# A change to a kernel

A Trainium2 kernel in raw Bass for eight cores. Each change is traced through the code before it is run; then its result is given, and at the end why.

## The inputs

From the reference program:

~~~python
kernel_name = 'mk_vit_tower_d1_tok_img768_r4_8f8e4e'
~~~

The reference program's inputs, by name, type and shape, before any split over the cores:

~~~text
x: float32 [64, 3, 224, 224]
L0_tok_W: float32 [192, 768]
L0_tok_b: float32 [192]
L0_attn_qkv_w: float32 [576, 192]
L0_attn_proj_w: float32 [192, 192]
L0_attn_proj_b: float32 [192]
L0_attn_rpe_w: float32 [16, 8]
L0_ffn_w_fc_sh: float32 [192, 192]
L0_ffn_w_proj_sh: float32 [192, 192]
L0_ffn_w1: float32 [8, 192, 192]
L0_ffn_w2: float32 [8, 192, 192]
L0_ffn_router_w: float32 [8, 192]
L0_ffn_balance_bias: float32 [8]
~~~

## The kernel

This version passes the check below. Parts that the changes do not touch are left out, as marked.

~~~python
import numpy as np
import concourse.bass as bass
from concourse import mybir
from concourse.alu_op_type import AluOpType as ALU
from contextlib import ExitStack
CORES = 8
IMAGES, CHANNELS, SIDE = 64, 3, 224
GRID = 14
PATCH = SIDE // GRID
TOKENS = GRID * GRID
C = 192
HEADS = 12
HD = C // HEADS
EXPERTS = 8
EPS = 1e-5
PAIRS = IMAGES // 2 // CORES
HALF = TOKENS // 2
TILES = 4
PT = 2 * TOKENS
# ... lines 20 to 25 left out
NEAR = 3
VD = C + HEADS * NEAR
HID = (EXPERTS + 1) * C
HT = (HID + 127) // 128
RT = EXPERTS * C // 128
SHARED = HT - RT
SHARED_ORDER = [*reversed(range(RT, HT))]
LAST_ROWS = HID - 128 * (HT - 1)
UNITS = 2 * HEADS // 2
OGROUPS = 2 * GROUPS
PROB_BUFS, HID_BUFS = 4, 8
# ... lines 37 to 46 stand in the diff
SLOTS = PAIRS * UNITS + Y_AT + 1
# ... lines 48 to 54 stand in the diff
LOW_CHI, LOW_HD, LOW_EXPERT, LOW_HEAD = range(4)
def buckets():
    alpha, beta, gamma = 1.9, 3.8, 15.2
    at = np.stack(np.meshgrid(np.arange(GRID), np.arange(GRID), indexing="ij"), -1).reshape(-1, 2).astype(np.float64)
    far = np.round(np.sqrt(((at[:, None] - at[None]) ** 2).sum(-1)))
    log = np.minimum(np.round(alpha + np.log(np.maximum(far, 1e-09) / alpha) / np.log(gamma / alpha) * (beta - alpha)), beta)
    b = np.where(far <= alpha, np.round(far).astype(np.int64), log.astype(np.int64))
    return b - b.min()
def window(half, bucket):
    b = buckets()[half * HALF:(half + 1) * HALF]
    cols = np.nonzero((b == bucket).any(0))[0]
    return int(cols.min()), int(cols.max()) + 1
def unit(U):
    return U // UNITS, U % UNITS // (HEADS // 2), U % (HEADS // 2)
def planned(table, S):
    return [(f, n) for f in reversed(range(PAIRS)) for n in table.get(S - UNITS * (f + 1), ())]
def qk_due(S):
    if S in QK_FIRST_AT:
        return [(0, QK_FIRST_AT.index(S) + 1)]
    return [((S - at) // UNITS + 1, g) for g, at in enumerate(QK_AT)
            if (S - at) % UNITS == 0 and 1 <= (S - at) // UNITS + 1 < PAIRS]
def has_short_products(S):
    p, s = divmod(S, UNITS)
    chain = IDLE_FROM <= p <= PAIRS and s in (INV_T_AT, SPREAD_AT, SPREAD_AT + 1, PROJ_AT, X2T_AT, HIDDEN_AT, ROUTE_AT)
    coming = p >= IDLE_FROM and (qk_due(S) or p + 1 < PAIRS and s in (V_AT[0], XT_AT))
    return bool(chain or coming or IDLE_FROM <= p < PAIRS and s == V_AT[1])
# ... lines 81 to 87 stand in the diff
    return sum(not by_vector(g, n) for g in range(f + 1) for n in range(i if g == f else RT))
def hid_at(f, i):
    return (RT * f + i) % HID_BUFS
def vit_kernel(nc, a, out):
    f32 = mybir.dt.float32
    f32r = mybir.dt.float32r
    u32 = mybir.dt.uint32
    ACT = mybir.ActivationFunctionType
    AX = mybir.AxisListType
    ctx = ExitStack()
    with ctx:
        def sb(name, shape, dt=f32):
            return ctx.enter_context(nc.sbuf_tensor(name, shape, dt))
        def sem(name):
            return ctx.enter_context(nc.semaphore(name))
# ... lines 103 to 112 left out
        masks = sb("masks", [HALF, 2, NEAR, TOKENS], mybir.dt.uint8)
        ident = sb("ident", [128, 128])
        selectors = sb("selectors", [SLOT + 2 * HEADS, RT * 128], f32r)
# ... lines 116 to 132 left out
        probs_rows = sb("probs", [128, PROB_BUFS, 2, 2, TOKENS])
        neg_max = sb("neg_max", [HALF, PROB_BUFS, 2, 2])
        prob_sum = sb("prob_sum", [HALF, 2, TILES, HEADS])
        inv_sum = sb("inv_sum", [HALF, TILES, 2, HEADS])
        probs_t = sb("probs_t", [HALF, 2, 2 * TOKENS])
        probs_th = sb("probs_th", [HALF, 2, 2, 2 * TOKENS], f32r)
        probs_tl = sb("probs_tl", [HALF, 2, 2, 2 * TOKENS], f32r)
# ... lines 140 to 154 left out
        probs = probs_rows[0:HALF]
        y = x[:].rearrange("q t k c -> q (t k c)")[0:HALF, 0:TILES * C].rearrange("q (t c) -> q t c", t=TILES)
        diff = v_raw[:, :, C:VD]
        logits_t = high[:].bitcast(f32)[LAST_ROWS:LAST_ROWS + EXPERTS, :]
        comb_t, inv_t = gates_t[0:2 * EXPERTS, :], gates_t[SLOT:SLOT + 2 * HEADS, :]
        expert_sel = selectors[0:2 * EXPERTS, :].rearrange("q (j n) -> q j n", j=RT)
# ... lines 161 to 163 left out
        bank = [ctx.enter_context(nc.psum_tensor(f"bank{i}", [128, 512], f32)) for i in range(8)]
        SCORE, PROBT, OUT, FC, GATE, Y = (0, 1), 2, 3, 4, 5, (6, 7)
        TOK = (FC, GATE)
        w_tok_in, norm_w_in, attn_w_in, masks_raw_in, fc_w_in, late_w_in = (
            sem("w_tok_in"), sem("norm_w_in"), sem("attn_w_in"), sem("masks_raw_in"), sem("fc_w_in"), sem("late_w_in"))
        x_in = [sem(f"x_in_{t}") for t in range(TILES)]
        masks_ready, fc_high_ready, fc_low_ready, selectors_ready = (
            sem("masks_ready"), sem("fc_high_ready"), sem("fc_low_ready"), sem("selectors_ready"))
        warm_in, constants_set = sem("warm_in"), sem("constants_set")
        weights_split, bias_w_ready, bias_w_in = sem("weights_split"), sem("bias_w_ready"), sem("bias_w_in")
        tok_ready, h_raw_in, h_ready, h_pb_ready = sem("tok_ready"), sem("h_raw_in"), sem("h_ready"), sem("h_pb_ready")
        stats_ready, moments_ready, var_ready, rstd_ready, xn_written, xn_ready = (
            [sem(name + which) for which in ("_1", "_2")]
            for name in ("stats_ready", "moments_ready", "var_ready", "rstd_ready", "xn_written", "xn_ready"))
# ... lines 178 to 185 stand in the diff
        inv_half, inv_ready, invt_ready, inv_high_in, inv_in = (
            sem("inv_half"), sem("inv_ready"), sem("invt_ready"), sem("inv_high_in"), sem("inv_in"))
        inv_spread, o_normed = sem("inv_spread"), sem("o_normed")
        proj_ready, h2_ready = sem("proj_ready"), sem("h2_ready")
        x2t_ready, x2t_high_in, x2t_in, logits_in, logits_ready, exp_ready = (
            sem("x2t_ready"), sem("x2t_high_in"), sem("x2t_in"), sem("logits_in"), sem("logits_ready"), sem("exp_ready"))
        routing = sem("routing")
        comb_ready, combt_ready, comb_high_in, combt_in = (
            sem("comb_ready"), sem("combt_ready"), sem("comb_high_in"), sem("combt_in"))
        gated_ready = sem("gated_ready")
        shared_ready, shared_relu, shared_hid = sem("shared_ready"), sem("shared_relu"), sem("shared_hid")
        fc_ready, gate_ready, gate_in, r_ready, squared, hid_by_pool, hid_by_vector, hid_used = (
            sem("fc_ready"), sem("gate_ready"), sem("gate_in"), sem("r_ready"), sem("squared"), sem("hid_by_pool"),
            sem("hid_by_vector"), sem("hid_used"))
        y_ready, y_in, y_stored = sem("y_ready"), sem("y_in"), sem("y_stored")
        fc_raw = hid[:].rearrange("q j t -> q (j t)")[:, 0:2 * HT * 128].rearrange("q (c n) -> q c n", c=2)
        qk_raw = probs_rows[:].rearrange("q a b c t -> q (a b c t)")[:, 0:4 * GROUPS * 128].rearrange("q (c n) -> q c n", c=2)
        SELECTOR_COLS = RT * 128 // 2
        selectors_raw = [t[0:SLOT + 2 * HEADS].rearrange("q t c -> q (t c)")[:, 0:SELECTOR_COLS] for t in (h[:, PAIRS - 2], h[:, PAIRS - 1])]
        masks_raw = [o[0:HALF].rearrange("q g t -> q (g t)")[:, 2 * VD:2 * VD + NEAR * TOKENS],
                     probs_t[:].rearrange("q j t -> q (j t)")[:, 0:NEAR * TOKENS]]
# ... lines 207 to 214 left out
                      (k_far[:], a["k_far"]), (w_vd_in[:, :, 0:C], a["w_v"])]
        mask_loads = [(masks_raw[half], a["masks"][:, half]) for half in range(2)]
        late_loads = [(b_proj[:], a["b_proj"])]
        late_loads += [(selectors_raw[i], a["selectors"][:, i * SELECTOR_COLS:(i + 1) * SELECTOR_COLS]) for i in range(2)]
        late_loads += [(expert_no[:], a["expert_no"]), (w_proj[:], a["w_proj"]), (b_rt[:], a["b_rt"]), (w_out[:], a["w_out"])]
        def plain(ap):
            return ap.bitcast(f32)
# ... lines 222 to 234 stand in the diff
            return (GATE, OUT)[i % 2] if spread_out(f, i) else GATE
        def hidden_done(engine, n):
            f, i = divmod(n, RT)
            if by_vector(f, i):
                engine.wait_ge(hid_by_vector, n + 1 - relus(f, i + 1))
            else:
                engine.wait_ge(hid_by_pool, relus(f, i + 1))
        def hid_buffer_free(engine, f, i):
            g, before = divmod(RT * f + i - HID_BUFS, RT)
            if g >= 0 and before == RT - 1:
                engine.wait_ge(y_ready, 2 * g + 2)
            elif g >= 0:
                engine.wait_ge(hid_used, (RT - 1) * g + before + 1)
# ... lines 248 to 276 left out
        def _(pool):
# ... lines 278 to 282 left out
            for half in range(2):
                pool.tensor_copy(masks[:, half].rearrange("q m t -> q (m t)"), masks_raw[half]).then_inc(masks_ready, 1)
# ... lines 285 to 287 left out
            def token_bias(q, b):
                pool.wait_ge(h_raw_in, 2 * (q - 1) + b + 1)
                pool.wait_ge(norm_w_in, 16 * len(norm_loads))
                tiles = h[:, q, 2 * b:2 * b + 2, :]
                pool.tensor_tensor(tiles, tiles, b_tok[:].to_broadcast([HALF, 2, C]), ALU.add).then_inc(h_ready, 1)
# ... lines 293 to 296 left out
            def v_low(q, b):
                pool.wait_ge(v_high_in, 2 * q + b + 1)
                for e in range(4):
                    at = v[:, 2 * b:2 * b + 2, e::4, :]
                    last = pool.tensor_tensor(
                        at[:, :, :, e * SLOT + HD:(e + 1) * SLOT],
                        v_raw[:, 2 * b:2 * b + 2, 0:C].rearrange("q t (g e d) -> q t g e d", e=4, d=HD)[:, :, :, e, :],
                        plain(at[:, :, :, e * SLOT:e * SLOT + HD]), ALU.subtract)
# ... lines 305 to 318 left out
            def gated_square(f, i):
                if by_vector(f, i):
                    return
                tile = hid[:, hid_at(f, i), :]
                pool.wait_ge(r_ready, relus(f, i + 1))
                pool.tensor_tensor(tile, tile, tile, ALU.mult).then_inc(squared, 1)
                pool.wait_ge(gate_in, RT * f + i + 1)
                pool.wait_ge(squared, relus(f, i + 1))
                pool.tensor_tensor(tile, tile, gate[:, i % 2, :], ALU.mult).then_inc(hid_by_pool, 1)
# ... lines 328 to 334 left out
                    pool.wait_ge(probs_high_ready, U + 1)
                pool.tensor_tensor(probs_tl[:, U % 2, jt, :], probs_t[:, jt, :],
                                   plain(probs_th[:, U % 2, jt, :]), ALU.subtract).then_inc(probs_low_ready, 1)
            inverse_std(0, 0)
            token_bias(1, 0)
            v_low(0, 0)
            token_bias(1, 1)
# ... lines 342 to 356 stand in the diff
                    selectors_rounded(SELECTORS_AT.index(S))
                if S in H_RAW_AT:
                    token_bias(*H_RAW_AT[S])
                if q < PAIRS and s == LN1_AT:
                    inverse_std(0, q)
                if p < PAIRS and s == V_AT[1]:
                    v_low(p, 1)
# ... lines 364 to 373 left out
        def _(act):
            def fc_high(j):
                cols = slice(j * 128, (j + 1) * 128)
                act.wait_ge(fc_w_in, 16)
                nc.scalar.copy(w_fc[:, 0, :, cols], fc_raw[:, :, cols]).then_inc(fc_high_ready, 1)
            def h_raw(q, b):
# ... lines 380 to 382 left out
                nc.scalar.copy(h[:, q, 2 * b:2 * b + 2, :],
                               bank[TOK[b]][0:HALF, 0:2 * C].rearrange("q (t c) -> q t c", t=2)).then_inc(h_raw_in, 1)
            def xt_out(q):
                for c in range(2):
                    act.wait_ge(xt_ready, 2 * q + c + 1)
                    nc.scalar.copy(xt[:, 0, :] if c == 0 else high[:], bank[xt_banks(q)[c]][:, 0:PT]).then_inc(xt_high_in, 1)
            def qk_high(q, g):
                act.wait_ge(qk_ready, 2 * GROUPS * q + 2 * g + 1)
                nc.scalar.copy(q_high[:, g, :], bank[qk_banks(q, g)[0]][:, 0:PT]).then_inc(qk_high_in, 1)
                act.wait_ge(qk_ready, 2 * GROUPS * q + 2 * g + 2)
                nc.scalar.activation(k[:, 0, g, :], bank[qk_banks(q, g)[1]][:, 0:PT], ACT.Identity,
                                     bias=k_far[:, 0:1]).then_inc(qk_high_in, 1)
            def v_out(q, b):
                act.wait_ge(v_ready, 2 * q + b + 1)
                before = UNITS * (q - 1) + UNITS // 2 * (b + 1)
                if q:
                    act.wait_ge(max_ready, 2 * before)
                    act.wait_ge(pv_done, before)
                source = bank[v_bank(q, b)][0:HALF, 0:2 * VD].rearrange("q (t c) -> q t c", t=2)
                nc.scalar.copy(v_raw[:, 2 * b:2 * b + 2, :], source).then_inc(v_raw_in, 1)
                for e in range(4):
# ... lines 404 to 422 stand in the diff
            def probst_out(U, jt):
                act.wait_ge(probst_ready, 2 * U + jt + 1)
                if jt == 0:
                    if U >= 2:
                        act.wait_ge(pv_done, U - 1)
                    nc.scalar.copy(probs_th[:, U % 2, jt, :], bank[PROBT][0:HALF, 0:PT])
                if U >= 1:
                    act.wait_ge(probs_low_ready, 2 * (U - 1) + jt + 1)
                nc.scalar.copy(probs_t[:, jt, :], bank[PROBT][0:HALF, 0:PT]).then_inc(probst_in, 1)
            def o_out(U):
                pair, img, hp = unit(U)
                act.wait_ge(pv_done, U + 1)
                if pair:
                    act.wait_ge(proj_ready, 2 * pair)
                nc.scalar.copy(o[:, hp // 2, img * TOKENS:(img + 1) * TOKENS], bank[OUT][:, 0:TOKENS]).then_inc(o_in, 1)
            def shared_out(f):
                for n in range(SHARED):
                    rows = rows_of(SHARED_ORDER[n])
                    act.wait_ge(shared_ready, SHARED * f + n + 1)
                    if n == 0:
                        nc.scalar.copy(logits_t, bank[chain_banks(f)[0]][LAST_ROWS:LAST_ROWS + EXPERTS, 0:PT]).then_inc(logits_in, 1)
                    nc.scalar.activation(hid[0:rows, HID_BUFS + n, :], bank[chain_banks(f)[n]][0:rows, 0:PT],
                                         ACT.Relu).then_inc(shared_relu, 1)
            def tile_out(f, i):
                if not by_vector(f, i):
                    act.wait_ge(fc_ready, RT * f + i + 1)
                    hid_buffer_free(act, f, i)
                    nc.scalar.activation(hid[:, hid_at(f, i), :], bank[fc_bank(f, i)][:, 0:PT], ACT.Relu).then_inc(r_ready, 1)
                act.wait_ge(gate_ready, RT * f + i + 1)
                if RT * f + i >= 2:
                    hidden_done(act, RT * f + i - 2)
                nc.scalar.copy(gate[:, i % 2, :], bank[gate_bank(f, i)][:, 0:PT]).then_inc(gate_in, 1)
            act.wait_ge(attn_w_in, 16 * len(attn_loads))
            h_raw(1, 0)
            xt_out(0)
# ... lines 458 to 464 stand in the diff
                chain = 0 <= f < PAIRS
                def outputs():
# ... lines 467 to 489 stand in the diff
                if p < PAIRS and s == V_AT[1]:
                    v_out(p, 1)
                if q < PAIRS and s == V_AT[0]:
                    v_out(q, 0)
                if q < PAIRS and s == XT_AT:
                    xt_out(q)
                if chain and s == X2T_AT:
                    for c in range(2):
                        act.wait_ge(x2t_ready, 2 * f + c + 1)
# ... lines 499 to 510 stand in the diff
                    fc_high(S)
                if s == PROJ_AT:
                    outputs()
                if chain and s == GATES_AT:
                    act.wait_ge(combt_ready, f + 1)
                    nc.scalar.copy(high[0:2 * EXPERTS, :], bank[GATE][0:2 * EXPERTS, 0:PT]).then_inc(comb_high_in, 1)
        @block.vector
        def _(dve):
            def value_weights():
                for c in range(2):
                    dve.wait_ge(bias_w_ready, c + 1)
                    nc.vector.tensor_copy(w_vd_in[:, c, C:VD], bank[Y[c]][:, 0:HEADS * NEAR]).then_inc(bias_w_in, 1)
# ... lines 523 to 538 left out
            def normalise_end(which, n, src):
# ... lines 540 to 542 left out
                elif n:
# ... lines 544 to 567 left out
            def qk_low(q, g):
                n = 2 * GROUPS * q + 2 * g
                dve.wait_ge(qk_high_in, n + 1)
                stack(queries[:, g, :], q_high[:, g, :], bank[qk_banks(q, g)[0]][:, 0:PT], LOW_HD).then_inc(qk_in, 1)
                dve.wait_ge(qk_high_in, n + 2)
                dve.wait_ge(qk_in, n + 1)
                nc.vector.scalar_tensor_tensor(out=k[:, 1, g, :], in0=bank[qk_banks(q, g)[1]][:, 0:PT], scalar=k_far[:, 0:1],
# ... lines 575 to 583 stand in the diff
                    for half in range(2):
                        lo, hi = window(half, m)
# ... lines 586 to 598 stand in the diff
                dve.wait_ge(o_in, OGROUPS * f + GROUPS + g + 1)
                nc.vector.tensor_tensor(o[:, g, :], bank[chain_banks(f)[g % 2]][:, 0:PT], o[:, g, :], ALU.mult).then_inc(o_normed, 1)
            def h2_from(f):
                for b in range(2):
                    dve.wait_ge(proj_ready, 2 * f + b + 1)
                    dve.wait_ge(h_pb_ready, f + 1)
                    rows = h[:, f, 2 * b:2 * b + 2, :]
# ... lines 606 to 612 left out
            def route(f):
# ... lines 614 to 638 left out
                then(nc.vector.tensor_reduce(weight_sum[:, 0], kept[:, 1], AX.X, ALU.add))
# ... lines 640 to 642 left out
                for copy in range(2):
                    nc.vector.tensor_tensor(comb[:, :, copy, :], kept[:, 1],
                                            weight_sum[:, 2].unsqueeze(2).to_broadcast([HALF, TILES, EXPERTS]),
                                            ALU.mult).then_inc(comb_ready, 1)
            def gated_square(f, i):
                value, tile = bank[fc_bank(f, i)][:, 0:PT], hid[:, hid_at(f, i), :]
                dve.wait_ge(fc_ready, RT * f + i + 1)
                dve.wait_ge(gate_in, RT * f + i + 1)
                hid_buffer_free(dve, f, i)
                nc.vector.scalar_tensor_tensor(out=tile, in0=value, scalar=0.0, in1=gate[:, i % 2, :],
                                               op0=ALU.max, op1=ALU.mult).then_inc(gated_ready, 1)
                dve.wait_ge(gated_ready, RT * f + i + 1 - relus(f, i + 1))
                nc.vector.tensor_tensor(tile, value, tile, ALU.mult).then_inc(hid_by_vector, 1)
            def y_out(f):
                for b in range(2):
# ... lines 658 to 660 left out
                    nc.vector.tensor_tensor(y[:, 2 * b:2 * b + 2, :],
                                            bank[Y[b]][0:HALF, 0:2 * C].rearrange("q (t c) -> q t c", t=2),
# ... lines 663 to 682 left out
            value_weights()
            xt_stacks(0)
            qk_low(0, 0)
            dve.wait_ge(masks_ready, 2)
            for S in range(SLOTS):
                p, s = divmod(S, UNITS)
                f, q = p - 1, p + 1
# ... lines 690 to 695 stand in the diff
                    for pair, g in qk_due(S):
                        qk_low(pair, g)
                    if chain and s == INV_T_AT:
                        dve.wait_ge(inv_high_in, f + 1)
                        stack(inv_t, high[0:2 * HEADS, :], bank[chain_banks(f)[0]][0:2 * HEADS, 0:PT], LOW_HEAD,
                              2 * HEADS).then_inc(inv_in, 1)
                    if chain and s == SPREAD_AT:
                        o_norm(f, 0)
                        o_norm(f, 1)
                    if chain and s == SPREAD_AT + 1:
                        o_norm(f, 2)
                    if q < PAIRS and s == XT_AT:
# ... lines 708 to 723 stand in the diff
                    stack(comb_t, high[0:2 * EXPERTS, :], bank[GATE][0:2 * EXPERTS, 0:PT], LOW_EXPERT,
                          2 * EXPERTS).then_inc(combt_in, 1)
                if chain and s == INV_AT:
                    dve.wait_ge(probs_ready, 2 * UNITS * (f + 1))
                    nc.vector.reciprocal(inv_sum[:, :, 0, :], prob_sum[:, f % 2]).then_inc(inv_half, 1)
                    dve.wait_ge(inv_half, f + 1)
                    nc.vector.tensor_copy(inv_sum[:, :, 1, :], inv_sum[:, :, 0, :]).then_inc(inv_ready, 1)
# ... lines 731 to 748 left out
        def _(pe):
            def bias_weights():
                pe.wait_ge(weights_split, 3)
                for c in range(2):
                    for kt, kn in ((0, CLO), (1, CHI)):
                        last = nc.tensor.matmul(bank[Y[c]][:, 0:HEADS * NEAR], w_qo[0:kn, kt, c * 128:(c + 1) * 128],
# ... lines 755 to 769 left out
            def patch_products(q, t):
# ... lines 771 to 773 left out
                elif t % 2 == 0 and q:
# ... lines 775 to 778 left out
                                            x[:, t, kt, :], w_tok[:, kt, :], start=kt == 0, stop=kt == KX - 1)
                last.then_inc(tok_ready, 1)
            def x_transposed(q):
                pe.wait_ge(xn_ready[0], q + 1)
                if 1 <= q <= IDLE_FROM:
                    pe.wait_ge(v_high_in, 2 * q)
                transposes(xt_banks(q), xt_ready)
            def qk_products(q, g):
                if 1 <= q <= IDLE_FROM and g == 0:
                    pe.wait_ge(xt_in, 2 * q + 2)
                elif 1 <= q <= IDLE_FROM:
                    pe.wait_ge(v_high_in, 2 * q + 1)
                    pe.wait_ge(qk_in, 2 * GROUPS * q + 2 * g)
                for i in range(2):
                    cols = slice((i * GROUPS + g) * 128, (i * GROUPS + g + 1) * 128)
                    if i and q > 1 and g == 0:
                        pe.wait_ge(exp_ready, q - 1)
                    channels(bank[qk_banks(q, g)[i]][:, 0:PT], lambda part, c: w_qk[:, part, c, cols],
                             lambda n: xt[:, n, :], False).then_inc(qk_ready, 1)
            def v_products(q, b):
                at = bank[v_bank(q, b)]
                if 1 <= q < IDLE_FROM + 1 - b:
                    pe.wait_ge(qk_in, 2 * GROUPS * q + (2 * GROUPS if b else 2))
                for t in (2 * b, 2 * b + 1):
                    last = channels(at[0:HALF, (t % 2) * VD:(t % 2 + 1) * VD], lambda part, c: w_vd[:, part, c],
                                    lambda n: xt[:, n, t * HALF:(t + 1) * HALF], True)
                last.then_inc(v_ready, 1)
# ... lines 806 to 812 stand in the diff
                high_rows = slice(slot * SLOT, slot * SLOT + HD)
                both = slice(slot * SLOT, (slot + 1) * SLOT)
                keys = slice(img * TOKENS, (img + 1) * TOKENS)
                for half in range(2):
                    at = bank[SCORE[e]][0:HALF, half * TOKENS:(half + 1) * TOKENS]
                    rows = slice(img * TOKENS + half * HALF, img * TOKENS + (half + 1) * HALF)
                    nc.tensor.matmul(at, queries[both, g, rows], k[both, 0, g, keys], start=True, stop=False)
                    last = nc.tensor.matmul(at, queries[high_rows, g, rows], k[high_rows, 1, g, keys], start=False, stop=True)
                last.then_inc(scores_ready, 1)
            def probs_transposed(U, jt):
                if jt == 0:
                    pe.wait_ge(probs_ready, 2 * U + 2)
                if U or jt:
                    pe.wait_ge(probst_in, 2 * U + jt)
                else:
                    pe.wait_ge(qk_in, 4)
                for e in range(2):
                    for half in range(2):
                        first = e * TOKENS + half * HALF
                        last = nc.tensor.transpose(bank[PROBT][0:HALF, first:first + HALF],
                                                   probs[:, U % PROB_BUFS, e, half, jt * HALF:(jt + 1) * HALF],
                                                   ident[0:HALF, 0:HALF])
                last.then_inc(probst_ready, 1)
            def values(U):
                pair, img, hp = unit(U)
                pe.wait_ge(probs_low_ready, 2 * U + 2)
                if hp == 0:
                    pe.wait_ge(v_in, 2 * pair + img + 1)
# ... lines 841 to 843 left out
                for i, (e, jt, part) in enumerate(terms):
                    last = nc.tensor.matmul(bank[OUT][:, 0:TOKENS], v[:, 2 * img + jt, 2 * hp + e, :],
                                            part[:, U % 2, jt, e * TOKENS:(e + 1) * TOKENS],
# ... lines 847 to 872 left out
            def first_product(f, at, j, rows):
                return channels(at, lambda part, c: w_fc[:, part, c, j * 128:j * 128 + rows], lambda n: x2t[:, f % 2, n, :], False)
# ... lines 875 to 881 left out
            def logits_transposed(f):
                pe.wait_ge(logits_in, f + 1)
                if f + 1 < IDLE_FROM:
# ... lines 885 to 887 left out
                                            logits_t[:, t * HALF:(t + 1) * HALF],
                                            ident[LAST_ROWS:LAST_ROWS + EXPERTS, LAST_ROWS:LAST_ROWS + EXPERTS],
                                            start=True, stop=True)
                last.then_inc(logits_ready, 1)
            def gates_transposed(f):
                pe.wait_ge(comb_ready, 3 * f + 3)
                if f:
# ... lines 895 to 900 stand in the diff
                last.then_inc(combt_ready, 1)
            def tile_products(f, i):
                if spread_out(f, i) and not spread_out(f, i - 1):
                    pe.wait_ge(o_in, ALL_UNITS // 2)
                    pe.wait_ge(probst_in, 2 * ALL_UNITS)
                before = RT * f + i - (2 if spread_out(f, i - 1) else 1)
                if before >= 0 and by_vector(*divmod(before, RT)):
                    hidden_done(pe, before)
                elif before >= 0:
                    pe.wait_ge(r_ready, relus(before // RT, before % RT + 1))
                first_product(f, bank[fc_bank(f, i)][:, 0:PT], i, 128).then_inc(fc_ready, 1)
                if i == 0:
                    pe.wait_ge(combt_in, f + 1)
                if before >= 0:
                    pe.wait_ge(gate_in, before + 1)
                nc.tensor.matmul(bank[gate_bank(f, i)][:, 0:PT], expert_sel[:, i, :], comb_t, start=True,
                                 stop=True).then_inc(gate_ready, 1)
            def second_product(f, n):
# ... lines 919 to 924 left out
                else:
                    hidden_done(pe, RT * f + j)
                for b in range(2):
                    if n == 0:
                        if f:
                            pe.wait_ge(y_in, 2 * (f - 1) + b + 1)
                        else:
                            pe.wait_ge(qk_in, 2 * GROUPS * (IDLE_FROM + 1))
                        nc.tensor.matmul(bank[Y[b]][0:HALF, 0:2 * C], nothing[:, 0:HALF], nothing, start=True, stop=False)
                    for t in (2 * b, 2 * b + 1):
                        last = nc.tensor.matmul(bank[Y[b]][0:HALF, (t % 2) * C:(t % 2 + 1) * C],
                                                tile[:, t * HALF:(t + 1) * HALF], w_out[0:rows, j, :],
                                                start=False, stop=n == HT - 1 and t % 2 == 1)
                    if n == HT - 1:
# ... lines 939 to 945 stand in the diff
                    return
                for pair, g in qk_due(S):
                    pe.wait_ge(qk_in, 2 * GROUPS * pair + 2 * g + 2)
                if s == INV_T_AT:
                    pe.wait_ge(inv_in, f + 1)
                if s == SPREAD_AT:
                    pe.wait_ge(o_normed, GROUPS * f + 2)
                if s == SPREAD_AT + 1:
                    pe.wait_ge(o_normed, GROUPS * f + 3)
                if p < PAIRS and s == V_AT[1]:
                    pe.wait_ge(v_high_in, 2 * p + 2)
                if s == PROJ_AT:
                    pe.wait_ge(h2_ready, 2 * f + 2)
                if q < PAIRS and s == XT_AT:
                    pe.wait_ge(xt_in, 2 * q + 2)
                if s == X2T_AT:
                    pe.wait_ge(x2t_in, 2 * f + 2)
                if s == HIDDEN_AT:
                    pe.wait_ge(shared_relu, SHARED * f + 2)
                if s == ROUTE_AT:
                    pe.wait_ge(exp_ready, f + 1)
                if q < PAIRS and s == V_AT[0]:
                    pe.wait_ge(v_high_in, 2 * q + 1)
            def short_products(S):
                p, s = divmod(S, UNITS)
# ... lines 971 to 977 stand in the diff
                    if pair:
                        qk_products(pair, g)
                if chain and s == INV_T_AT:
                    inverse_transposed(f)
                if chain and s == SPREAD_AT:
                    spread(f, 0)
                    spread(f, 1)
# ... lines 985 to 1013 left out
            qk_products(0, 0)
            patch_products(1, 3)
            pe.wait_ge(bias_w_in, 3)
            pe.wait_ge(constants_set, 3)
            v_products(0, 0)
            scores(0, 0)
            scores(0, 1)
# ... lines 1021 to 1047 stand in the diff
                    gates_transposed(p - 1)
def lay_out(i):
    f = np.float32
    def two(w):
        return np.ascontiguousarray(np.stack([w[:CLO], np.concatenate([w[CLO:], w[CLO:]])], 1))
    r = {}
    x = i["x"].reshape(CORES * PAIRS, 2, CHANNELS, GRID, PATCH, GRID, PATCH).transpose(0, 2, 4, 6, 1, 3, 5)
# ... lines 1055 to 1084 left out
    b = buckets().reshape(2, HALF, TOKENS)
    r["masks"] = np.ascontiguousarray(np.stack([b == m for m in range(NEAR)], 2).transpose(1, 0, 2, 3).reshape(HALF, 2, -1).astype(f))
    r["ident"] = np.eye(128, dtype=f)
    twice = lambda n: np.tile(np.arange(n), 2)[:, None]
    r["selectors"] = np.zeros((SLOT + 2 * HEADS, RT * 128), f)
    r["selectors"][:2 * EXPERTS] = twice(EXPERTS) == np.arange(RT * 128) // C
# ... lines 1091 to 1096 left out
def kernel(**inputs):
# ... lines 1098 to 1108 left out
    return np.concatenate([got.results[c]["out"].reshape(IMAGES // CORES, TOKENS, C) for c in range(CORES)])
~~~

## The check

Each version is built for the chip and then run in the instruction-level simulator with its race detector on. The run must end, and the outputs must be finite and agree with the reference within bounds. A version can fail by a data race, a semaphore race, a deadlock, NaN or inf, wrong values, a read of memory that it has not written, or a refusal by the build. The simulator fills memory that was never written with NaN and refuses most reads of bytes that still belong to an earlier tile.

## Change 1, to the kernel above

~~~diff
--- before.py
+++ after.py
@@ -37,10 +37,10 @@
 WARMERS = 3
 VECTOR_TILES, LAST_VECTOR_TILES = (0, 6, 10), (0, 2, 4, 6, 8, 9, 11)
 ALL_UNITS = PAIRS * UNITS
-PROBT_LAG, VALUE_LAG = 2, 3
+PROBT_LAG, VALUE_LAG = 1, 2
 INV_AT, INV_T_AT, SPREAD_AT, PROJ_AT, XN2_AT, X2T_AT, HIDDEN_AT, ROUTE_AT, GATES_AT = 0, 1, 2, 4, 5, 6, 7, 8, 9
-TILES_FROM, SECOND_LAG, TWO_TILES = GATES_AT + 1, 2, 4
-TILES_AT = {TILES_FROM + n: tuple(i for i in range(RT) if i - (i >= TWO_TILES) == n) for n in range(RT - 1)}
+TILES_FROM, SECOND_LAG = GATES_AT + 1, 2
+TILES_AT = {TILES_FROM + i: (i,) for i in range(RT)}
 SECOND_AT = {S + SECOND_LAG: tuple(SHARED + i for i in tiles) for S, tiles in TILES_AT.items()}
 SECOND_AT[TILES_FROM + SECOND_LAG] = (0, 1, 2)
 Y_AT = max(SECOND_AT) + 1
@@ -48,7 +48,6 @@
 LN1_AT, XN_AT, XT_AT, PROJ_BIAS_AT = 2, 3, 5, 5
 QK_AT, V_AT = (8, 10, 11), (9, 3)
 QK_FIRST_AT, SELECTORS_AT, PATCHES_FROM = (0, 1), (1, 2), 3
-EARLY_RESULTS = (6,)
 PATCHES_AT = {PATCHES_FROM + TILES * (n - 2) + t: (n, t) for n in range(2, PAIRS) for t in range(TILES)}
 H_RAW_AT = {PATCHES_FROM + TILES * (n - 2) + 2 * b + 1: (n, b) for n in range(2, PAIRS) for b in range(2)}
 IDLE_FROM = (UNITS + min(SECOND_AT)) // UNITS
@@ -81,7 +80,7 @@
 def spread_out(f, i):
     if i < 0:
         f, i = f - 1, RT - 1
-    return UNITS * (f + 1) + TILES_FROM + i - (i >= TWO_TILES) > ALL_UNITS + VALUE_LAG
+    return UNITS * (f + 1) + TILES_FROM + i > ALL_UNITS + VALUE_LAG
 def by_vector(f, i):
     return i in (LAST_VECTOR_TILES if f == PAIRS - 1 else VECTOR_TILES)
 def relus(f, i):
@@ -178,8 +177,8 @@
         xt_ready, xt_high_in, xt_in = sem("xt_ready"), sem("xt_high_in"), sem("xt_in")
         qk_ready, qk_high_in, qk_in = sem("qk_ready"), sem("qk_high_in"), sem("qk_in")
         v_ready, v_raw_in, v_high_in, v_in = sem("v_ready"), sem("v_raw_in"), sem("v_high_in"), sem("v_in")
-        scores_ready, scores_in, biased, max_ready, probs_ready = (
-            sem("scores_ready"), sem("scores_in"), sem("biased"), sem("max_ready"), sem("probs_ready"))
+        scores_ready, biased, max_ready, probs_ready = (
+            sem("scores_ready"), sem("biased"), sem("max_ready"), sem("probs_ready"))
         probst_ready, probst_in, probs_high_ready, probs_low_ready = (
             sem("probst_ready"), sem("probst_in"), sem("probs_high_ready"), sem("probs_low_ready"))
         pv_done, o_in = sem("pv_done"), sem("o_in")
@@ -222,13 +221,13 @@
         def qk_banks(q, g):
             return (SCORE, (PROBT, OUT), (FC, GATE))[g] if q == 0 else coming_banks(q - 1)
         def coming_banks(p):
-            return Y if p < IDLE_FROM else SCORE
+            return Y if p < IDLE_FROM else (FC, GATE) if p < PAIRS else SCORE
         def v_bank(q, b):
             return Y[0] if q == 0 and b == 0 else coming_banks(q - 1 + b)[1]
         def xt_banks(q):
             return coming_banks(q - 1) if q else SCORE
         def chain_banks(f):
-            return (FC, GATE) if f + 1 < IDLE_FROM else SCORE
+            return (FC, GATE) if f + 1 < PAIRS else SCORE
         def fc_bank(f, i):
             return (FC, PROBT)[i % 2] if spread_out(f, i) else FC
         def gate_bank(f, i):
@@ -342,15 +341,12 @@
             for S in range(SLOTS):
                 p, s = divmod(S, UNITS)
                 f, q = p - 1, p + 1
-                now = planned(TILES_AT, S)
                 if 0 <= S - PROBT_LAG < ALL_UNITS:
                     low_probs(S - PROBT_LAG, 0)
-                for tile in now[:1]:
+                for tile in planned(TILES_AT, S):
                     gated_square(*tile)
                 if 0 <= S - PROBT_LAG < ALL_UNITS:
                     low_probs(S - PROBT_LAG, 1)
-                for tile in now[1:]:
-                    gated_square(*tile)
                 if S < HT:
                     fc_low(S)
                 if S in SELECTORS_AT:
@@ -404,19 +400,14 @@
                     last = nc.scalar.copy(v[:, 2 * b:2 * b + 2, e::4, e * SLOT:e * SLOT + HD],
                                           source[:, :, 0:C].rearrange("q t (g e d) -> q t g e d", e=4, d=HD)[:, :, :, e, :])
                 last.then_inc(v_high_in, 1)
-            def scores_out(U):
-                for e in range(2):
-                    act.wait_ge(scores_ready, 2 * U + e + 1)
-                    if e == 0 and U >= PROB_BUFS:
-                        act.wait_ge(probst_ready, 2 * (U - PROB_BUFS + 1))
-                    nc.scalar.copy(probs[:, U % PROB_BUFS, e].rearrange("q i t -> q (i t)"),
-                                   bank[SCORE[e]][0:HALF, 0:PT]).then_inc(scores_in, 1)
             def exponentials(U, e):
                 pair, img, hp = unit(U)
                 act.wait_ge(max_ready, 2 * U + e + 1)
+                if e == 0 and U >= PROB_BUFS:
+                    act.wait_ge(probst_ready, 2 * (U - PROB_BUFS + 1))
                 for half in range(2):
                     last = nc.scalar.activation(
-                        probs[:, U % PROB_BUFS, e, half, :], probs[:, U % PROB_BUFS, e, half, :], ACT.Exp,
+                        probs[:, U % PROB_BUFS, e, half, :], bank[SCORE[e]][0:HALF, half * TOKENS:(half + 1) * TOKENS], ACT.Exp,
                         bias=neg_max[:, U % PROB_BUFS, e, half:half + 1],
                         accum_out=prob_sum[:, pair % 2, 2 * img + half, 2 * hp + e:2 * hp + e + 1])
                 last.then_inc(probs_ready, 1)
@@ -458,7 +449,6 @@
             qk_high(0, 0)
             v_out(0, 0)
             h_raw(1, 1)
-            scores_out(0)
             for S in range(SLOTS):
                 p, s = divmod(S, UNITS)
                 f, q = p - 1, p + 1
@@ -467,23 +457,25 @@
                     U = S - VALUE_LAG - 1
                     if 0 <= U < ALL_UNITS and U % 2 == 1:
                         o_out(U)
-                if S + 1 < ALL_UNITS:
-                    scores_out(S + 1)
+                if S in QK_FIRST_AT:
+                    qk_high(*qk_due(S)[0])
+                if S < ALL_UNITS:
+                    exponentials(S, 0)
                 if 0 <= S - PROBT_LAG < ALL_UNITS:
                     probst_out(S - PROBT_LAG, 0)
-                if 0 <= S - 1 < ALL_UNITS:
-                    exponentials(S - 1, 0)
-                tiles = planned(TILES_AT, S)
-                for tile in tiles[:1]:
+                for tile in planned(TILES_AT, S):
                     tile_out(*tile)
                 if s != PROJ_AT:
                     outputs()
+                if S < ALL_UNITS:
+                    exponentials(S, 1)
                 if chain and s == ROUTE_AT:
                     act.wait_ge(logits_ready, f + 1)
                     nc.scalar.activation(sig[:, 0].rearrange("q t e -> q (t e)"),
                                          bank[coming_banks(p)[1]][0:HALF, PT:PT + TILES * EXPERTS], ACT.Exp, scale=-1.0).then_inc(exp_ready, 1)
                 for pair, g in qk_due(S):
-                    qk_high(pair, g)
+                    if pair:
+                        qk_high(pair, g)
                 if chain and s == INV_T_AT:
                     act.wait_ge(invt_ready, f + 1)
                     nc.scalar.copy(high[0:2 * HEADS, :], bank[chain_banks(f)[0]][0:2 * HEADS, 0:PT]).then_inc(inv_high_in, 1)
@@ -499,12 +491,8 @@
                         nc.scalar.copy(x2t[:, f % 2, 0, :] if c == 0 else high[:], bank[chain_banks(f)[c]][:, 0:PT]).then_inc(x2t_high_in, 1)
                 if chain and s == HIDDEN_AT:
                     shared_out(f)
-                if 0 <= S - 1 < ALL_UNITS:
-                    exponentials(S - 1, 1)
                 if 0 <= S - PROBT_LAG < ALL_UNITS:
                     probst_out(S - PROBT_LAG, 1)
-                for tile in tiles[1:]:
-                    tile_out(*tile)
                 if S in H_RAW_AT:
                     h_raw(*H_RAW_AT[S])
                 if S < HT:
@@ -575,9 +563,8 @@
                                                in1=plain(k[:, 0, g, :]), op0=ALU.add, op1=ALU.subtract).then_inc(qk_in, 1)
             def bias(U, e):
                 pair, img, hp = unit(U)
-                sc = probs[:, U % PROB_BUFS, e]
                 done = 2 * U + e
-                dve.wait_ge(scores_in, done + 1)
+                dve.wait_ge(scores_ready, done + 1)
                 if hp == 0 and e == 0:
                     dve.wait_ge(v_raw_in, 2 * pair + img + 1)
                 for i, m in enumerate((2, 1, 0)):
@@ -586,13 +573,17 @@
                         if i:
                             dve.wait_ge(biased, 6 * done + 2 * i + half - 1)
                         at = (2 * hp + e) * NEAR + m
+                        sc = bank[SCORE[e]][0:HALF, half * TOKENS + lo:half * TOKENS + hi]
                         nc.vector.scalar_tensor_tensor(
-                            out=sc[:, half, lo:hi], in0=masks[:, half, m, lo:hi],
-                            scalar=diff[:, 2 * img + half, at:at + 1], in1=sc[:, half, lo:hi],
+                            out=sc, in0=masks[:, half, m, lo:hi],
+                            scalar=diff[:, 2 * img + half, at:at + 1], in1=sc,
                             op0=ALU.mult, op1=ALU.add).then_inc(biased, 1)
             def row_max(U, e):
                 dve.wait_ge(biased, 12 * U + 6 * e + 6)
-                nc.vector.tensor_reduce(neg_max[:, U % PROB_BUFS, e, :], probs[:, U % PROB_BUFS, e], AX.X, ALU.max,
+                if U >= PROB_BUFS:
+                    dve.wait_ge(probs_ready, 2 * (U - PROB_BUFS) + e + 1)
+                nc.vector.tensor_reduce(neg_max[:, U % PROB_BUFS, e, :],
+                                        bank[SCORE[e]][0:HALF, 0:PT].rearrange("q (i t) -> q i t", i=2), AX.X, ALU.max,
                                         negate=True).then_inc(max_ready, 1)
             def o_norm(f, g):
                 dve.wait_ge(inv_spread, GROUPS * f + g + 1)
@@ -690,6 +681,7 @@
                 chain = 0 <= f < PAIRS
                 if S < ALL_UNITS:
                     bias(S, 0)
+                    row_max(S, 0)
                 if s == Y_AT % UNITS and 0 <= p - 1 - Y_AT // UNITS < PAIRS:
                     y_out(p - 1 - Y_AT // UNITS)
                 def short_results():
@@ -708,16 +700,15 @@
                         xt_stacks(q)
                     if chain and s == X2T_AT:
                         x2t_stacks(f)
-                if S in QK_FIRST_AT or s in EARLY_RESULTS:
+                if S in QK_FIRST_AT:
                     short_results()
                 if S < ALL_UNITS:
                     bias(S, 1)
-                    row_max(S, 0)
                     row_max(S, 1)
                 for tile in planned(TILES_AT, S):
                     if by_vector(*tile):
                         gated_square(*tile)
-                if S not in QK_FIRST_AT and s not in EARLY_RESULTS:
+                if S not in QK_FIRST_AT:
                     short_results()
                 if chain and s == GATES_AT:
                     dve.wait_ge(comb_high_in, f + 1)
@@ -806,7 +797,7 @@
             def scores(U, e):
                 pair, img, hp = unit(U)
                 if U:
-                    pe.wait_ge(scores_in, 2 * U + e - 1)
+                    pe.wait_ge(probs_ready, 2 * U + e - 1)
                 g, slot = divmod(2 * hp + e, 4)
                 if img == 0:
                     pe.wait_ge(qk_in, 2 * GROUPS * pair + 2 * g + 2)
@@ -895,6 +886,8 @@
                     pe.wait_ge(gate_in, RT * f)
                 else:
                     pe.wait_ge(shared_relu, SHARED)
+                if IDLE_FROM <= f + 1 and f + 2 < PAIRS:
+                    pe.wait_ge(v_high_in, 2 * (f + 2) + 1)
                 for t in range(TILES):
                     last = nc.tensor.transpose(bank[GATE][0:2 * EXPERTS, t * HALF:(t + 1) * HALF],
                                                comb[:, t].rearrange("q a e -> q (a e)"), ident[0:HALF, 0:HALF])
@@ -939,7 +932,14 @@
                         last.then_inc(y_ready, 1)
                     elif b == 1 and not shared:
                         last.then_inc(hid_used, 1)
-            def scores_banks_free(S):
+            def tile_taken(f, i):
+                n = RT * f + i
+                if by_vector(f, i):
+                    hidden_done(pe, n)
+                else:
+                    pe.wait_ge(r_ready, relus(f, i + 1))
+                pe.wait_ge(gate_in, n + 1)
+            def short_results_taken(S):
                 p, s = divmod(S, UNITS)
                 f, q = p - 1, p + 1
                 if not has_short_products(S):
@@ -971,7 +971,12 @@
                 f, q = p - 1, p + 1
                 chain = 0 <= f < PAIRS
                 if has_short_products(S):
-                    pe.wait_ge(scores_in, 2 * min(S + 2, ALL_UNITS))
+                    if p == PAIRS:
+                        pe.wait_ge(probs_ready, 2 * ALL_UNITS)
+                        short_results_taken(S - 1)
+                    else:
+                        for tile in planned(TILES_AT, S):
+                            tile_taken(*tile)
                 if chain and s == ROUTE_AT:
                     logits_transposed(f)
                 for pair, g in qk_due(S):
@@ -1021,27 +1026,26 @@
             qk_products(0, 1)
             for S in range(SLOTS):
                 p, s = divmod(S, UNITS)
-                scores_banks_free(S - 1)
                 if S + 1 < ALL_UNITS:
                     scores(S + 1, 0)
-                    scores(S + 1, 1)
                 if S == 0:
                     pe.wait_ge(h_raw_in, 2)
                     qk_products(0, GROUPS - 1)
                 if 0 <= S - PROBT_LAG < ALL_UNITS:
                     probs_transposed(S - PROBT_LAG, 0)
-                tiles = planned(TILES_AT, S)
-                for tile in tiles[:1]:
+                if p < PAIRS:
+                    short_results_taken(S - 1)
+                for tile in planned(TILES_AT, S):
                     tile_products(*tile)
                 if S in PATCHES_AT:
                     patch_products(*PATCHES_AT[S])
+                if S + 1 < ALL_UNITS:
+                    scores(S + 1, 1)
+                if 0 <= S - PROBT_LAG < ALL_UNITS:
+                    probs_transposed(S - PROBT_LAG, 1)
                 short_products(S)
                 for tile in planned(SECOND_AT, S):
                     second_product(*tile)
-                if 0 <= S - PROBT_LAG < ALL_UNITS:
-                    probs_transposed(S - PROBT_LAG, 1)
-                for tile in tiles[1:]:
-                    tile_products(*tile)
                 if 0 <= S - VALUE_LAG < ALL_UNITS:
                     values(S - VALUE_LAG)
                 if 0 <= p - 1 < PAIRS and s == GATES_AT:
~~~

### Trace

1. Hunks in order.
 - PROBT_LAG 1, VALUE_LAG 2; TILES_AT gives one tile per slot, SECOND_AT and Y_AT follow.
 - EARLY_RESULTS goes; spread_out is re-derived.
 - Semaphore scores_in goes.
 - coming_banks gives (FC, GATE) for p = 2, 3; chain_banks gives (FC, GATE) for f < 3.
 - Pool slot order changes.
 - ACT: scores_out goes, exponentials read bank SCORE[e], slot order changes.
 - DVE: bias works in place in PSUM, row_max reads PSUM with a new probs_ready wait, order changes.
 - PE: scores waits on probs_ready; gates_transposed gains a v_high_in wait; tile_taken and short_results_taken appear; slot order changes.

2. Constants: PAIRS 4, UNITS 12, ALL_UNITS 48, RT 12, HT 14, SHARED 2. TILES_AT is 10..21, SECOND_AT 12..23, Y_AT 24, SLOTS 73, IDLE_FROM 2. Tiles run one per slot from S=22 to 69, seconds to 71, y at 72. `s == Y_AT % UNITS` is s=0 with f = p-3; f=0 gives S=36, and its last second product is at S=35. The loop covers all.

3. Are the new DVE operands legal? bias has in0 masks (SBUF uint8), in1 and out fp32 in one SCORE bank: one PSUM tensor input, 4-byte writes. row_max takes one PSUM input. ACT reads PSUM and writes probs. The Trainium skill's PSUM page limits VectorE to one PSUM tensor input, and that holds.

4. Who shares SCORE[e]? PE scores(U,e) increments scores_ready to 2U+e+1; DVE bias waits for it; row_max waits `biased` 12U+6e+6; ACT waits `max_ready, 2 * U + e + 1`; PE scores(U+1,e) waits `probs_ready, 2 * (U+1) + e - 1` = 2U+e+1. For U=0, e=0: 1, 1, 6, 1, 1. While ACT reads SCORE[0], DVE biases SCORE[1], a different bank. Of the three passes m=2,1,0 of one half, the last two wait 6*done+2i+half-1, which covers the previous write to that half. No collision of the kind the PSUM page warns about.

5. Are probs and neg_max reused safely? exp(U,0) waits `probst_ready, 2*(U-3)`, both transposes of U-4, from PE slot U-3. For U=4: 2. row_max(4,0) waits probs_ready 1, row_max(4,1) waits 2: the last readers of that neg_max slot. Old qk_raw data in probs is consumed before scores exist, and exp comes later still.

6. Start-up. Slot 0 ACT: qk_high(0,1), exp(0,0), exp(0,1). DVE: bias, row_max(0,0), qk_low(0,1), bias, row_max(0,1). PE: scores(1,0) waits probs_ready 1, then qk_products(0,2). Slot 1: ACT takes qk_high(0,2), already issued by PE; probs_transposed(0,0) waits qk_in 4, freeing PROBT and OUT. No circle.

7. Middle slot S, with a tile. PE: scores(S+1,0) needs exp(S,0), ACT's first act; probs_transposed(S-1,0) needs exp(S-1,1); tile; scores(S+1,1) needs exp(S,1), after tile_out, whose fc and gate products are already issued; probs_transposed(S-1,1) needs probst_out(S-1,0), before tile_out. Then tile_taken may wait for DVE's gated_square of slot S: it follows row_max(S,1) and needs gate_in from ACT's tile_out. Neither needs short_products(S). values(S-2) needs Pool low_probs(S-2,1), slot S-1.

8. Does o_out at the shifted lag circle with proj? U=12·pair+1 falls at s=4, and waits `proj_ready, 2 * pair`. outputs() is deferred to ACT's slot end there. Everything ACT does before it in that slot depends on PE work ahead of short_products. PE runs proj, then values(12·pair+2), whose OUT release can come from that o_out. At pair 1, slot 16: proj_ready 2 is issued first. The deferral closes it. o_norm at s=2, 3 needs o_in 6f+5 and 6f+6; the last comes from U=12p-1, ACT slot 12p+2.

9. Do chain work and tiles collide in FC/GATE? First tile S=22: chain f=0 is finished, gates_transposed(0) waited shared_relu 2, and the gate product waits combt_in 1. At S=25 (p=2, s=1), tile (0,3) is issued, then tile_taken waits its relu or vector product plus gate_in 4, then inverse_transposed(1) enters FC. At S=26 short_results_taken(25) waits inv_in 2 before tile (0,4). s=3 has spread(1,2) in FC and v_products(2,1) in GATE; S=28 waits o_normed 6 and v_high_in 6. s=5 XT is taken by xt_in 8, s=6 by x2t_in 4, s=7 by shared_relu 4.

10. s=8, p=2: logits in GATE, then qk_products(3,0), whose second half waits exp_ready 2; ACT runs that Exp before qk_high. S=33 waits qk_in 20, issues tile (0,11), then v_products(3,0) in GATE. gates_transposed(1) at that slot's end also writes GATE: `IDLE_FROM <= f + 1 and f + 2 < PAIRS` is true for f=1 and waits v_high_in 7, along with gate_in 12. Tile (1,0) waits combt_in 2. qk(3,1) and qk(3,2) at s=10, 11 are released by 22 and 24. At S=36 the helper still runs for slot 35.

11. p=3: chain f=2 at s=1..8 has the same pairing; logits go to GATE and S=45 waits exp_ready 3. Gates at s=9 wait gate_in 24; no v product exists there.

12. p=4: chain f=3 is in SCORE, after probs_ready 96 and short_results_taken(S-1). s=5 has no short products, so s=6 skips the h2_ready wait; the transposes need the normalised h2, produced after the proj banks are read. The unseen normalise lines carry that order. Tiles (2,0)..(2,4) stay in FC/GATE; (2,5) at S=51 is the first spread one, with waits o_in 24 and probst_in 96, met by ACT slots 50 and 48.

13. Y: f=0's second products at S=24 wait qk_in 18, past the last Y use, qk(2,2). v_bank(2,1) is now GATE, so not Y. For f=1 at S=48 y_in of f=0 comes at DVE slot 36.

14. Shared `high`: writes at s=1, 5, 6, 9. Each previous reader is waited through inv_in, xt_in, x2t_in or combt_in on PE for p = 2, 3. At p=1 its waits are unchanged. probs_th slot U%2 is guarded by `pv_done, U - 1`, values(U-2) in slot U; the ACT write for U is in slot U+1.

15. v and v_raw reuse: v_out(q,1) at S=12q+3 waits pv_done 12q, reached in PE slot 12q+1; v_out(q,0) waits 12(q-1)+6, reached in slot 12(q-1)+7. Both precede.

16. The riskiest access is GATE at S=33, shared by tile, v product and gates; the v_high_in 7 wait closes it. No printed line leaves a race or a circle, so the forecast is that it passes, with residual risk in left-out waits.

Verdict before the run: it passes the check (chance of passing: 80 in 100).

### Result

The version passed the check. It also gave the right result on a Trainium2 chip.

## Why change 1 passed

A near version deadlocked:

~~~text
DeadlockException: Deadlock detected!
simulate(): machine quiescent with 30 timeline(s) still parked — deadlock:
  core 0 I-133: parked on SemWait { wait: SyncWait { sync_type: semaphore, id: 111, ant_name: Some("fc_high_ready"), wait_mode: sem_ge_imm, wait_value: Some(1), wait_reg: None }, receive_overhead_ns: 35 }
  core 0 I-2058: parked on SemWait { wait: SyncWait { sync_type: semaphore, id: 139, ant_name: Some("qk_high_in"), wait_mode: sem_ge_imm, wait_value: Some(3), wait_reg: None }, receive_overhead_ns: 7 }
[cut]
~~~

From that version to this one:

~~~diff
--- before.py
+++ after.py
@@ -49,5 +49,4 @@
 QK_AT, V_AT = (8, 10, 11), (9, 3)
 QK_FIRST_AT, SELECTORS_AT, PATCHES_FROM = (0, 1), (1, 2), 3
-EARLY_RESULTS = (6,)
 PATCHES_AT = {PATCHES_FROM + TILES * (n - 2) + t: (n, t) for n in range(2, PAIRS) for t in range(TILES)}
 H_RAW_AT = {PATCHES_FROM + TILES * (n - 2) + 2 * b + 1: (n, b) for n in range(2, PAIRS) for b in range(2)}
@@ -459,4 +458,6 @@
                     if 0 <= U < ALL_UNITS and U % 2 == 1:
                         o_out(U)
+                if S in QK_FIRST_AT:
+                    qk_high(*qk_due(S)[0])
                 if S < ALL_UNITS:
                     exponentials(S, 0)
@@ -474,5 +475,6 @@
                                          bank[coming_banks(p)[1]][0:HALF, PT:PT + TILES * EXPERTS], ACT.Exp, scale=-1.0).then_inc(exp_ready, 1)
                 for pair, g in qk_due(S):
-                    qk_high(pair, g)
+                    if pair:
+                        qk_high(pair, g)
                 if chain and s == INV_T_AT:
                     act.wait_ge(invt_ready, f + 1)
@@ -699,5 +701,5 @@
                     if chain and s == X2T_AT:
                         x2t_stacks(f)
-                if S in QK_FIRST_AT or s in EARLY_RESULTS:
+                if S in QK_FIRST_AT:
                     short_results()
                 if S < ALL_UNITS:
@@ -707,5 +709,5 @@
                     if by_vector(*tile):
                         gated_square(*tile)
-                if S not in QK_FIRST_AT and s not in EARLY_RESULTS:
+                if S not in QK_FIRST_AT:
                     short_results()
                 if chain and s == GATES_AT:
@@ -776,5 +778,5 @@
                 if 1 <= q <= IDLE_FROM and g == 0:
                     pe.wait_ge(xt_in, 2 * q + 2)
-                elif q:
+                elif 1 <= q <= IDLE_FROM:
                     pe.wait_ge(v_high_in, 2 * q + 1)
                     pe.wait_ge(qk_in, 2 * GROUPS * q + 2 * g)
~~~

The weakest place is the start of the loop. On the Vector queue slot 0 runs `row_max(0, 0)`, `short_results()` with `qk_low(0, 1)`, then `bias(0, 1)` and `row_max(0, 1)`. `qk_low(0, 1)` waits for `qk_high_in` 3. On ACT, `exponentials(0, 1)` waits for `max_ready` 2, which only `row_max(0, 1)` gives. The added `if S in QK_FIRST_AT: qk_high(*qk_due(S)[0])` puts the copy ahead of both exponentials, and its products were issued before the loop.

The near version ran `qk_high(0, 1)` after `exponentials(S, 1)`. ACT waited for `row_max(0, 1)`, which stood behind a wait for ACT's own later copy. The message shows that wait, `qk_high_in` 3. The `fc_high_ready` 1 wait fits too, since `fc_high(0)` closes ACT's slot 0.

Two more circles stood in the near version (not run). `EARLY_RESULTS = (6,)` put `x2t_stacks(0)` before `row_max(18, 1)`, while ACT's copies follow `exponentials(18, 1)`. `elif q:` made PE wait for `v_high_in` 7 in `qk_products(3, 0)` at S=32, before it issues `v_products(3, 0)` at S=33. The rule is from the code: each queue is in order, so no wait may need something later on its own queue.

The trace in hindsight. The forecast was right. Step 6 decided it: it lists `qk_high(0,1)` before both exponentials on ACT and `qk_low(0,1)` between the two row maxima on the Vector queue. Step 13 is false in "For f=1 at S=48": `second_product(1, 0)` runs at S = 24 + 12 = 36, the same slot as `y_out(0)`, which needs only products up to S=35, so the wait still closes. Step 14's list of writes to `high` is short by one: `logits_t` is a view of `high`, and `shared_out` writes it at s=7. PE reads it in `logits_transposed` at s=8, and the gate copy at s=9 writes rows 0 to 15, not its rows 64 to 71, so no fault follows. Step 12 rested on left-out normalise lines; the pass settles that doubt for the simulator, and the chip gave the right result. The removed early place for s=6 was listed in step 1 and not tested.

To carry over. When a softmax is moved to read scores straight from PSUM, list each slot's order on ACT and on the Vector queue, and check that every copy a mid-slot Vector step waits for is issued on ACT before the exponential that needs the later row maximum.
